# Key-stack copies for the high and middle parts moved from the sync queue to the scalar engine's queue in both attention layers

A Trainium2 kernel in raw Bass, reviewed for correctness before it was run.

## The reference

~~~python
import numpy as np
import jax
import jax.numpy as jnp
def _softmax(x, axis=-1):
    return jax.nn.softmax(x, axis=axis)
def _gelu(x):
    return jax.nn.gelu(x, approximate=True)
def _silu(x):
    return jax.nn.silu(x)
def _sigmoid(x):
    return jax.nn.sigmoid(x)
def _layernorm(x, axis=-1, eps=1e-05):
    m = jnp.mean(x, axis=axis, keepdims=True)
    v = jnp.var(x, axis=axis, keepdims=True)
    return (x - m) / jnp.sqrt(v + eps)
def _scatter_add(tgt, idx, src, axis=0):
    return tgt.at[idx].add(src)
def _segment_sum(src, seg, n):
    return jax.ops.segment_sum(src, seg, n)
kernel_name = 'mk_seq_postln_d2_jaxref_r8_b075c5'
def setup_inputs(seed: int=0):
    np.random.seed(seed)
    _w = jnp.asarray
    def _L0_attn_setup():
        import jax, jax.numpy as jnp
        import numpy as np
        import math
        D_MODEL = 256
        NUM_HEAD = 16
        HEAD_DIM = D_MODEL // NUM_HEAD
        def _trunc_normal(key, shape, std):
            return jax.random.truncated_normal(key, -3.0, 3.0, shape, dtype=jnp.float32) * std
        key = jax.random.key(seed)
        kx, kp, ko = jax.random.split(key, 3)
        b, s = (4, 256)
        x = jax.random.normal(kx, (b, s, D_MODEL), dtype=jnp.float32)
        sigma_p = math.sqrt(2.0 / (D_MODEL + 3 * D_MODEL))
        w_project = _trunc_normal(kp, (3 * D_MODEL, D_MODEL), sigma_p)
        sigma_o = math.sqrt(2.0 / (D_MODEL + D_MODEL))
        w_out = _trunc_normal(ko, (D_MODEL, D_MODEL), sigma_o)
        return {'x': x, 'w_project': w_project, 'w_out': w_out}
    _L0_attn_in = _L0_attn_setup()
    def _L0_ffn_setup():
        import jax, jax.numpy as jnp
        import numpy as np
        HIDDEN = 256
        INTER = 704
        B, S = (2, 256)
        def _ternary(key, shape):
            return jax.random.randint(key, shape, -1, 2).astype(jnp.float32)
        key = jax.random.key(seed)
        ks = jax.random.split(key, 7)
        x = jax.random.normal(ks[0], (B, S, HIDDEN), dtype=jnp.float32)
        gate_w = _ternary(ks[1], (INTER, HIDDEN))
        up_w = _ternary(ks[2], (INTER, HIDDEN))
        down_w = _ternary(ks[3], (HIDDEN, INTER))
        gate_s = jax.random.uniform(ks[4], (INTER,), minval=0.01, maxval=0.1, dtype=jnp.float32)
        up_s = jax.random.uniform(ks[5], (INTER,), minval=0.01, maxval=0.1, dtype=jnp.float32)
        down_s = jax.random.uniform(ks[6], (HIDDEN,), minval=0.01, maxval=0.1, dtype=jnp.float32)
        return {'x': x, 'gate_w': gate_w, 'up_w': up_w, 'down_w': down_w, 'gate_s': gate_s, 'up_s': up_s, 'down_s': down_s}
    _L0_ffn_in = _L0_ffn_setup()
    def _L1_attn_setup():
        import jax, jax.numpy as jnp
        import numpy as np
        HIDDEN = 256
        HEADS = 16
        HEAD_DIM = HIDDEN // HEADS
        key = jax.random.key(seed)
        ks = jax.random.split(key, 9)
        B, S = (2, 256)
        x = jax.random.normal(ks[0], (B, S, HIDDEN), dtype=jnp.float32)
        scale = 1.0 / np.sqrt(HIDDEN)
        Wq = jax.random.normal(ks[1], (HIDDEN, HIDDEN), dtype=jnp.float32) * scale
        Wk = jax.random.normal(ks[2], (HIDDEN, HIDDEN), dtype=jnp.float32) * scale
        Wv = jax.random.normal(ks[3], (HIDDEN, HIDDEN), dtype=jnp.float32) * scale
        Wo = jax.random.normal(ks[4], (HIDDEN, HIDDEN), dtype=jnp.float32) * scale
        bq = jnp.zeros((HIDDEN,), dtype=jnp.float32)
        bk = jnp.zeros((HIDDEN,), dtype=jnp.float32)
        bv = jnp.zeros((HIDDEN,), dtype=jnp.float32)
        bo = jnp.zeros((HIDDEN,), dtype=jnp.float32)
        return {'x': x, 'Wq': Wq, 'bq': bq, 'Wk': Wk, 'bk': bk, 'Wv': Wv, 'bv': bv, 'Wo': Wo, 'bo': bo}
    _L1_attn_in = _L1_attn_setup()
    def _L1_ffn_setup():
        import jax, jax.numpy as jnp
        import numpy as np
        D_MODEL = 256
        D_EXPERT = 1024
        EPS = 1e-08
        def ternary_quant(w):
            scale = jnp.mean(jnp.abs(w)) + EPS
            q = jnp.clip(jnp.round(w / scale), -1.0, 1.0) * scale
            return w + jax.lax.stop_gradient(q - w)
        key = jax.random.key(seed)
        k_x, k_up, k_gate, k_down = jax.random.split(key, 4)
        std_in = 1.0 / np.sqrt(D_MODEL)
        std_exp = 1.0 / np.sqrt(D_EXPERT)
        return {'x': jax.random.normal(k_x, (4, 256, D_MODEL), dtype=jnp.float32), 'W_up': jax.random.normal(k_up, (D_EXPERT, D_MODEL), dtype=jnp.float32) * std_in, 'W_gate': jax.random.normal(k_gate, (D_EXPERT, D_MODEL), dtype=jnp.float32) * std_in, 'W_down': jax.random.normal(k_down, (D_MODEL, D_EXPERT), dtype=jnp.float32) * std_exp}
    _L1_ffn_in = _L1_ffn_setup()
    _d = {'L0_attn_x': _L0_attn_in['x'], 'L0_attn_w_project': _L0_attn_in['w_project'], 'L0_attn_w_out': _L0_attn_in['w_out'], 'L0_ffn_gate_w': _L0_ffn_in['gate_w'], 'L0_ffn_up_w': _L0_ffn_in['up_w'], 'L0_ffn_down_w': _L0_ffn_in['down_w'], 'L0_ffn_gate_s': _L0_ffn_in['gate_s'], 'L0_ffn_up_s': _L0_ffn_in['up_s'], 'L0_ffn_down_s': _L0_ffn_in['down_s'], 'L1_attn_Wq': _L1_attn_in['Wq'], 'L1_attn_bq': _L1_attn_in['bq'], 'L1_attn_Wk': _L1_attn_in['Wk'], 'L1_attn_bk': _L1_attn_in['bk'], 'L1_attn_Wv': _L1_attn_in['Wv'], 'L1_attn_bv': _L1_attn_in['bv'], 'L1_attn_Wo': _L1_attn_in['Wo'], 'L1_attn_bo': _L1_attn_in['bo'], 'L1_ffn_W_up': _L1_ffn_in['W_up'], 'L1_ffn_W_gate': _L1_ffn_in['W_gate'], 'L1_ffn_W_down': _L1_ffn_in['W_down']}
    _x0 = _d['L0_attn_x']
    _d['L0_attn_x'] = jax.random.normal(jax.random.fold_in(jax.random.key(seed), 1), (4, 256, 256), dtype=_x0.dtype)
    del _x0
    return _d
def reference(L0_attn_x, L0_attn_w_project, L0_attn_w_out, L0_ffn_gate_w, L0_ffn_up_w, L0_ffn_down_w, L0_ffn_gate_s, L0_ffn_up_s, L0_ffn_down_s, L1_attn_Wq, L1_attn_bq, L1_attn_Wk, L1_attn_bk, L1_attn_Wv, L1_attn_bv, L1_attn_Wo, L1_attn_bo, L1_ffn_W_up, L1_ffn_W_gate, L1_ffn_W_down):
    def _L0_attn_ref(x, w_project, w_out):
        import jax, jax.numpy as jnp
        import numpy as np
        import math
        D_MODEL = 256
        NUM_HEAD = 16
        HEAD_DIM = D_MODEL // NUM_HEAD
        def _trunc_normal(key, shape, std):
            return jax.random.truncated_normal(key, -3.0, 3.0, shape, dtype=jnp.float32) * std
        b, s, d = x.shape
        qkv = jnp.einsum('bsd,od->bso', x, w_project)
        qkv = qkv.reshape(b, s, 3, NUM_HEAD, HEAD_DIM)
        qkv = jnp.transpose(qkv, (2, 0, 3, 1, 4))
        q, k, v = (qkv[0], qkv[1], qkv[2])
        att = jnp.einsum('bhqd,bhkd->bhqk', q, k) / math.sqrt(HEAD_DIM)
        causal = jnp.triu(jnp.ones((s, s), dtype=bool), k=1)
        att = jnp.where(causal[None, None, :, :], jnp.float32(-1000000000.0), att)
        att = jax.nn.softmax(att, axis=-1)
        out = jnp.einsum('bhqk,bhkd->bhqd', att, v)
        out = jnp.transpose(out, (0, 2, 1, 3)).reshape(b, s, d)
        return jnp.einsum('bsd,od->bso', out, w_out)
    def _L0_ffn_ref(x, gate_w, up_w, down_w, gate_s, up_s, down_s):
        import jax, jax.numpy as jnp
        import numpy as np
        HIDDEN = 256
        INTER = 704
        B, S = (2, 256)
        def _ternary(key, shape):
            return jax.random.randint(key, shape, -1, 2).astype(jnp.float32)
        b, s, h = x.shape
        xf = x.reshape(b * s, h)
        g = jnp.einsum('th,ih->ti', xf, gate_w) * gate_s
        u = jnp.einsum('th,ih->ti', xf, up_w) * up_s
        hdn = jax.nn.silu(g) * u
        out = jnp.einsum('ti,hi->th', hdn, down_w) * down_s
        return out.reshape(b, s, -1)
    def _L1_attn_ref(x, Wq, bq, Wk, bk, Wv, bv, Wo, bo):
        import jax, jax.numpy as jnp
        import numpy as np
        HIDDEN = 256
        HEADS = 16
        HEAD_DIM = HIDDEN // HEADS
        B, S, H = x.shape
        nh, hd = (HEADS, HEAD_DIM)
        q = (x @ Wq.T + bq).reshape(B, S, nh, hd).transpose(0, 2, 1, 3)
        k = (x @ Wk.T + bk).reshape(B, S, nh, hd).transpose(0, 2, 1, 3)
        v = (x @ Wv.T + bv).reshape(B, S, nh, hd).transpose(0, 2, 1, 3)
        scores = jnp.einsum('bhqd,bhkd->bhqk', q, k) / np.sqrt(hd)
        causal = jnp.tril(jnp.ones((S, S), dtype=bool))
        scores = jnp.where(causal[None, None], scores, -jnp.inf)
        probs = jax.nn.softmax(scores, axis=-1)
        attn = jnp.einsum('bhqk,bhkd->bhqd', probs, v)
        y = attn.transpose(0, 2, 1, 3).reshape(B, S, H)
        return y @ Wo.T + bo
    def _L1_ffn_ref(x, W_up, W_gate, W_down):
        import jax, jax.numpy as jnp
        import numpy as np
        D_MODEL = 256
        D_EXPERT = 1024
        EPS = 1e-08
        def ternary_quant(w):
            scale = jnp.mean(jnp.abs(w)) + EPS
            q = jnp.clip(jnp.round(w / scale), -1.0, 1.0) * scale
            return w + jax.lax.stop_gradient(q - w)
        wu = ternary_quant(W_up)
        wg = ternary_quant(W_gate)
        wd = ternary_quant(W_down)
        up = jnp.einsum('bsd,ed->bse', x, wu)
        gate = jnp.einsum('bsd,ed->bse', x, wg)
        hidden = jax.nn.silu(up) * gate
        return jnp.einsum('bse,de->bsd', hidden, wd)
    x = L0_attn_x
    x = _layernorm(x + _L0_attn_ref(x, L0_attn_w_project, L0_attn_w_out), axis=-1)
    x = _layernorm(x + _L0_ffn_ref(x, L0_ffn_gate_w, L0_ffn_up_w, L0_ffn_down_w, L0_ffn_gate_s, L0_ffn_up_s, L0_ffn_down_s), axis=-1)
    x = _layernorm(x + _L1_attn_ref(x, L1_attn_Wq, L1_attn_bq, L1_attn_Wk, L1_attn_bk, L1_attn_Wv, L1_attn_bv, L1_attn_Wo, L1_attn_bo), axis=-1)
    x = _layernorm(x + _L1_ffn_ref(x, L1_ffn_W_up, L1_ffn_W_gate, L1_ffn_W_down), axis=-1)
    return x
_drawn_inputs = setup_inputs
def setup_inputs(seed=0):
    import zlib
    import numpy as np
    out = dict(_drawn_inputs(seed))
    spreads = {'L1_attn_bq': (0.0, 0.418),
     'L1_attn_bk': (0.0, 0.8),
     'L1_attn_bv': (0.0, 0.1),
     'L1_attn_bo': (0.0, 0.1)}
    factors = {}
    for name, (base, spread) in spreads.items():
        noise = np.random.default_rng([zlib.crc32(name.encode()), seed]).standard_normal(out[name].shape)
        drawn = base * np.exp(spread * noise) if base else spread * noise
        out[name] = jnp.asarray(drawn.astype(out[name].dtype))
    for name, factor in factors.items():
        out[name] = (out[name] * factor).astype(out[name].dtype)
    return out
~~~

## The kernel before

This version passed the check below.

Parts that the change does not touch are left out, as marked.

~~~python
from contextlib import ExitStack
import concourse.bass as bass
from concourse import mybir
fp32 = mybir.dt.float32
f32r = mybir.dt.float32r
bf16 = mybir.dt.bfloat16
ALU = mybir.AluOpType
ACT = mybir.ActivationFunctionType
NB, T, D = 4, 256, 256
H, HD = 16, 16
NS = 8
P = 128
KT = D // P
TT = T // P
INTER = 704
MT0 = -(-INTER // P)
EXPERT = 1024
MT1 = EXPERT // P
EPS = 1e-5
QEPS = 1e-8
SC = 1.0 / HD ** 0.5
NEG = -3.0e38
NGI = 4
Q_BLOCKS = (0, 0, 1, 0, 1, 2)
K_BLOCKS = (0, 1, 0, 2, 1, 0)
KP = len(Q_BLOCKS) * HD
PREP0 = 7
PREP1 = 4
TERN = 6
TENSOR_STEPS = """
# ... lines 31 to 45 left out
SCALAR_STEPS = """
    PREPA:000 XPARTS:000 PREPA:001 QK:000 PREPA:002 XPARTS:010 SPLIT:000 PREPA:003 QK:001 SPLIT:001 XPARTS:020 V:000
    PREP0:000 XPARTS:030 V:010 V:020 QK:010 SPLIT:010 QK:011 PREP0:001 SPLIT:011 QK:020 PREP0:002-3 SPLIT:020 QK:021
    MX:000 SPLIT:021 QK:030 ST:000-1 PREP0:004 SPLIT:030 QK:031 PREP0:005 PV:000 ST:002 SPLIT:031 ST:003-5 PV:001
    ST:006 PV:002 MX:010 PREP0:006 ST:007 ST:010 PV:003 ST:011 V:030 ST:012-3 YT:000 MX:020 PV:010 ST:014-5 PV:011
    ST:016 PV:012 ST:017 ST:020-1 PV:013 ST:022 MX:030 ST:023-4 PV:020 YT:010 PV:021 XT:000 ST:025-7 PV:022 ST:030
    GU:000 PV:023 ST:031 XT:010 ST:032 HI:000 ST:033 PV:030 ST:034 YT:020 ST:035 GU:001 PV:031 ST:036 HI:001 PV:032
    ST:037 GU:002 PV:033 HI:002 GU:010 HI:010 YT:030 XT:020 GU:011 PREP1:000-1 GU:012 PREP1:002 XT:100 PREP1:003
    HI:011-2 GU:020-1 HI:020-1 GU:022 QK:100 XT:030 HI:022 QK:101 SPLIT:100-1 XT:110 GU:030-1 HI:030 GU:032 HI:031
    QK:110 HI:032 QK:111 SPLIT:110 TERN:100 XT:120 V:100 SPLIT:111 MX:100 V:110 QK:120 ST:100 XT:130 SPLIT:120
    QK:121 ST:101-2 V:120 SPLIT:121 ST:103 PV:100 ST:104 PV:101 ST:105 QK:130-1 SPLIT:130 PV:102 ST:106-7 SPLIT:131
    TERN:106 PV:103 V:130 MX:110 YT:100 ST:110-4 PV:110-1 MX:120 ST:115-7 ST:120 PV:112 ST:121 PV:113 ST:122 XT:200
    ST:123 TERN:1012 PV:120 ST:124-5 PV:121 ST:126-7 YT:110 PV:122-3 MX:130 ST:130-2 YT:120 ST:133 XT:210 ST:134-5
# ... lines 59 to 62 left out
VECTOR_STEPS = """
# ... lines 64 to 75 left out
GPSIMD_STEPS = """
    SPLIT:000-1 PREP0:000 SPLIT:010 PREP0:001 SPLIT:011 PREP0:002-3 SPLIT:020-1 ST:000-1 PREP0:004 ST:002-3
    PREP0:005 ST:004-5 SPLIT:030 ST:006 PREP0:006 ST:007 ST:010-1 SPLIT:031 ST:012-7 ST:020-1 LN:000 ST:022-7 LN:010
    ST:030-1 HI:000 ST:032-7 HI:001-2 LN:020 LN:100 HI:010 PREP1:000-1 LN:030 HI:011-2 PREP1:002-3 HI:020-2
    SPLIT:100-1 LN:110 LN:120 HI:030-2 SPLIT:110-1 LN:130 TERN:102-3 SPLIT:120 ST:100-2 SPLIT:121 ST:103 TERN:104-5
    ST:104-5 SPLIT:130 ST:106-7 TERN:108-10 SPLIT:131 ST:110-4 TERN:1011 ST:115-7 LN:200 ST:120-7 TERN:1014-16
    LN:210 ST:130-2 TERN:1017 ST:133-5 LN:220 ST:136-7 HI:100-3 HI:110-2 LN:300 HI:113 LN:230 HI:120-3 HI:130-1
    LN:310 HI:132-3 LN:320 LN:330
"""
SYNC_STEPS = """
    QK:000 QK:001 SPLIT:000-1 PREPA:003 MINUS:000-2 SCALES:000 QK:010 SPLIT:010 PREP0:001 SPLIT:011 QK:011 QK:020
    MX:000 PREP0:003 SPLIT:020 QK:021 SPLIT:021 QK:030 MX:010 QK:031 SPLIT:030-1 MX:020 MX:030 PREP0:006 QK:100
    SPLIT:100-1 QK:101 PREP1:003 QK:110 SPLIT:110-1 MX:100 QK:111 SPLIT:120 QK:120 SPLIT:121 QK:121 TERN:105
    QK:130-1 SPLIT:130 MX:110 SPLIT:131 MX:120 TERN:1011 MX:130 LN:300 LN:310 LN:320 LN:330
"""
def steps(text):
    found = []
    for word in text.split():
        kind, at = word.split(":")
        first, _, last = at[2:].partition("-")
        found += [(kind, int(at[0]), int(at[1]), part) for part in range(int(first), int(last or first) + 1)]
    return found
def program(nc, x_nat, x_tr, a0, f0gu, f0dn, gs, us, ds_row, a1, bqk, brow, f1, out):
# ... lines 99 to 102 left out
    for kind in {q[0] for w in walked for q in w}:
        runs = [[q for q in w if q[0] == kind] for w in walked]
        run = max(runs, key=len) if kind in ("LN", "XT") else sorted({q for r in runs for q in r})
        assert all(r == [q for q in run if q in r] for r in runs), kind
        count.update({q: n + 1 for n, q in enumerate(run)})
    def nth(step, l=0, b=0, i=0):
        return count[(step, l, b, i)]
    st_steps = [q for q in order if q[0] == "ST"]
    of_residual = [q for q in dve_order if q[0] in ("O", "D", "LN")]
    assert all(q[1:3] == (2 * p[1] + (p[0] == "D"), p[2]) for p, q in zip(of_residual[::2], of_residual[1::2]))
    def ln_of(step, l, b):
        return nth("LN", 2 * l + (step == "D"), b)
    batches = [(l, b) for l in range(2) for b in range(NB)]
    def users(l, b):
        return [q for q in batches if q < (l, b) and q[1] % 3 == b % 3]
    ctx = ExitStack()
    with ctx:
        def sb(name, shape, dt=fp32):
            return ctx.enter_context(nc.sbuf_tensor(name, shape, dt))
        def sem(name):
            return ctx.enter_context(nc.semaphore(name))
# ... lines 124 to 145 left out
        ds_b = sb("ds_b", [P, D])
        part_of = [[sb(f"{name}_part{n}", [P, 2 * T], bf16) for n in range(3)] for name in "qk"]
        left = [sb(f"{name}_left", [P, 2 * T]) for name in "qk"]
        q_region = sb("q_region", [P, NB * NS, T], f32r)
        q_stacks = q_region[:, :, :].rearrange("p n t -> p (n t)").bitcast(bf16).rearrange("p (n h t) -> p n h t", n=NB, h=H)
        q_stack = [q_stacks[:, n, :, :] for n in range(NB)]
        k_stack = [sb(f"k_stack{n}", [P, H, T], bf16) for n in range(3)]
        v_aug = [sb(f"v_aug{n}", [P, TT, H, 2 * HD]) for n in range(3)]
        masked = sb("masked", [P, 2, T + P], bf16)
# ... lines 155 to 172 left out
        piece, junk, b_row = hf, th, th[1][0:1, :]
        def hidden(l, b, part, kt):
            if l == 0:
                at = MT0 * (2 * (b % 2) + part) + kt
                return q_region[:, at:at + 2, :]
            if b % 2 == 0 or part == 0:
                at = NS * (1 if b % 2 else (3, 0)[part]) + kt
                return q_region[:, at:at + 2, :]
            at = KT * EXPERT + kt % 4 * T
# ... lines 182 to 188 left out
        pairs = [ctx.enter_context(nc.psum_tensor(f"pair{n}", [P, 2, 512], fp32)) for n in range(4)]
# ... lines 190 to 195 left out
        q_stacked = [sem(f"q_stacked{n}") for n in range(NB)]
        k_stacked = [sem(f"k_stacked{n}") for n in range(3)]
        max_rows = sem("max_rows")
        stored = sem("stored")
# ... lines 200 to 214 left out
        tern_done = sem("tern_done")
        qk_mm, v_mm, s_mm, mx_mm, st_mm = (sem(n) for n in ("qk_mm", "v_mm", "s_mm", "mx_mm", "st_mm"))
        pv_mm, ut_mm, yt_mm, o_mm, xt_mm = (sem(n) for n in ("pv_mm", "ut_mm", "yt_mm", "o_mm", "xt_mm"))
        gu_mm, d_mm = sem("gu_mm"), sem("d_mm")
        qk_hi = sem("qk_hi")
        qk_left = sem("qk_left")
        qk_mid = sem("qk_mid")
        qk_lo = sem("qk_lo")
        v_done = sem("v_done")
        max_taken = sem("max_taken")
# ... lines 225 to 246 left out
        pool_own = sem("pool_own")
        def last_reader(step, k):
            kind, l, b, i = step
            n = count[step]
# ... lines 251 to 256 left out
        SINGLE = {"S": 2, "D": 1, "QK": 1, "V": 1, "MX": 1, "PV": 1, "UT": 2, "YT": 1, "O": 1, "XT": 1, "TERN": 1}
        banks_of, before, held, taken = {}, {}, {}, {n: -8 + n for n in range(8)}
        for now, step in enumerate(order):
            kind, choices, mine = step[0], [], []
            if kind in ("ST", "GU"):
                choices = [(2, 3), (4, 5)] + ([(0, 1)] if kind == "GU" else [])
            elif kind in SINGLE and (kind != "TERN" or step[3] % TERN == 1):
                choices = [(n,) for n in (0, 1, 6, 7)]
            for k in range(SINGLE.get(kind, 1) if choices else 0):
# ... lines 266 to 269 left out
            held.update({n: (step, k) for k, c in enumerate(mine) for n in c})
        def place(step, k=0):
            c = banks_of[step][k]
            return pairs[c[0] // 2] if len(c) == 2 else pairs[c[0] // 2][:, c[0] % 2, :]
        def first_keys(a):
            return a.rearrange("p (c t) -> p c t", t=P)[:, 0:3:2, :]
        def xcols(b):
            return slice(b * T, (b + 1) * T)
        raw_a = raw[:, :].rearrange("p (k n) -> p k n", k=KT)
        W0 = MT0 * P
        def part_of_gate_up(k):
            kt, part = k // 2, k % 2
            return slice(part * W0, (part + 1) * W0), slice((2 * kt + part) * W0, (2 * kt + part + 1) * W0)
        def ternary_piece(step_no):
            m, r = step_no // TERN, step_no % TERN - 2
            c = slice(512 * r, 512 * (r + 1))
            return m, c, (gu_hi, gu_lo, dn)[m][:, c]
        block = ctx.enter_context(nc.Block())
        @block.sync
        def _(sp):
            for n, b in enumerate((0, None, 1, None)):
                c = slice(n * D, (n + 1) * D)
                sp.dma_start(raw_a[:, :, c], a0[:, :, c]).then_inc(a0_in[n], 16)
                if b is not None:
                    sp.dma_start(xT_raw[:, :, xcols(b)], x_tr[:, :, xcols(b)]).then_inc(xT_in[b], 16)
            for b in range(2, NB):
                sp.dma_start(xT_raw[:, :, xcols(b)], x_tr[:, :, xcols(b)]).then_inc(xT_in[b], 16)
            sp.dma_start(x[:, :, :], x_nat).then_inc(x_in, 16)
            sp.dma_start(gs_c[:, :], gs).then_inc(scales_in, 16)
            sp.dma_start(us_c[:, :], us).then_inc(scales_in, 16)
            sp.dma_start(ds_b[:, :], ds_row.partition_broadcast(P)).then_inc(scales_in, 16)
            sp.dma_start(qk_bias[:, :], bqk).then_inc(bias_in, 16)
            sp.dma_start(b_row[:, :], brow).then_inc(bias_in, 16)
            for step, l, b, i in sp_order:
                if step == "PREPA" and i == 3:
                    sp.wait_ge(wa0_lo, 4)
                    sp.dma_start(raw[:, 0:2 * W0], f0gu[:, 0, :]).then_inc(raw_in, 16)
                if step == "PREP0" and i == 1:
                    sp.wait_ge(w_lo, 2)
                    sp.dma_start(raw[:, 0:2 * W0], f0gu[:, 1, :]).then_inc(raw_in, 16)
                if step == "PREP0" and i == 3:
                    sp.wait_ge(w_lo, 4)
                    sp.dma_start(raw[:, 0:MT0 * D], f0dn).then_inc(raw_in, 16)
                if step == "PREP0" and i == PREP0 - 1:
                    sp.wait_ge(dn_scaled, 3)
                    sp.dma_start(raw[:, :], a1).then_inc(raw_in, 16)
                if step == "PREP1" and i == PREP1 - 1:
                    sp.wait_ge(w_lo, PREP0 + PREP1)
                    sp.dma_start(raw[:, :], f1[:, 0, :]).then_inc(raw_in, 16)
                if step == "TERN" and i in (TERN - 1, 2 * TERN - 1):
                    m = i // TERN
                    sp.wait_ge(tern_done, 4 * (m + 1))
                    sp.dma_start(raw[:, :], f1[:, m + 1, :]).then_inc(raw_in, 16)
                if step == "MINUS":
                    sp.wait_ge(consts, 1)
                    sp.dma_start(k_stack[i][KP:KP + 2, :, :].rearrange("p h t -> p (h t)"),
                                 minus_ones[:, :]).then_inc(minus_rows, 16)
                if step in ("QK", "SPLIT"):
                    n = (b - l) % NB
                    stack, stacked, blocks = ((q_stack[n], q_stacked[n], Q_BLOCKS),
                                              (k_stack[b % 3], k_stacked[b % 3], K_BLOCKS))[i]
                if step == "QK":
                    if i == 0 and l == 1 and b == 0:
                        sp.wait_ge(st_mm, nth("ST", 0, NB - 1, NS - 1))
                    if i == 0 and l == 1 and b > 0:
                        sp.wait_ge(d_mm, nth("D", 0, NB - 2 if b == 1 else NB - 1))
                    if i == 1 and users(l, b):
                        sp.wait_ge(st_mm, nth("ST", *users(l, b)[-1], NS - 1))
                    sp.wait_ge(qk_hi, nth("QK", l, b, i))
                    for r in range(len(blocks)):
                        if blocks[r] == 0:
                            sp.dma_start(stack[r:KP:len(blocks), :, :].rearrange("p h t -> p (h t)"),
                                         part_of[i][0][:, :]).then_inc(stacked, 16)
                if step == "SPLIT":
                    for n, done in ((1, qk_mid), (2, qk_lo)):
                        sp.wait_ge(done, nth("SPLIT", l, b, i))
                        for r in range(len(blocks)):
                            if blocks[r] == n:
                                sp.dma_start(stack[r:KP:len(blocks), :, :].rearrange("p h t -> p (h t)"),
                                             part_of[i][n][:, :]).then_inc(stacked, 16)
                if step == "SCALES":
                    sp.wait_ge(bias_split, 2)
                    sp.dma_start(b_parts[1:2, :].bitcast(fp32), b_lo[:, :].bitcast(fp32)).then_inc(bias_moved, 16)
                if step == "MX":
                    sp.wait_ge(maxT_done, nth("MX", l, b))
                    sp.dma_start(q_stack[(b - l) % NB][KP:KP + 2, :, :].rearrange("p h t -> p (h t)"),
                                 maxT[:, :]).then_inc(max_rows, 16)
                if step == "LN" and l == 3:
                    sp.wait_ge(ln_done, nth("LN", l, b))
                    sp.dma_start(out[:, TT * b:TT * (b + 1), :], x[:, TT * b:TT * (b + 1), :]).then_inc(stored, 16)
            sp.wait_ge(stored, 16 * NB)
        @block.tensor
        def _(pe):
            def take(step, k=0):
                for reader in sorted((last_reader(*q) for q in before[step][k]), key=lambda r: r[1]):
                    pe.wait_ge(*reader)
                return place(step, k)
            def three(o, w_hi, w_lo, m_hi, m_lo, first, last):
                nc.tensor.matmul(o, w_hi, m_hi, start=first, stop=False)
                nc.tensor.matmul(o, w_hi, m_lo, start=False, stop=False)
                return nc.tensor.matmul(o, w_lo, m_hi, start=False, stop=last)
            def tokens_by_features(o, a_hi, a_lo, base, cols, bias):
                for tt in range(TT):
                    tok = slice(base + tt * P, base + (tt + 1) * P)
                    oo = o[:, tt * D:(tt + 1) * D]
                    for kt in range(KT):
                        last = three(oo, a_hi[:, kt, tok], a_lo[:, kt, tok], wa_hi[:, kt, cols], wa_lo[:, kt, cols],
                                     kt == 0, kt == KT - 1 and bias is None)
                    if bias is not None:
                        last = nc.tensor.matmul(oo, ones_rows[:, :], b_parts[:, bias], start=False, stop=True)
                return last
            for step, l, b, i in order:
                key = (step, l, b, i)
                if step == "QK":
                    if l == 0:
                        pe.wait_ge(wa0_lo, i + 1)
                        pe.wait_ge(xT_done, b + 1)
                    else:
                        pe.wait_ge(w_lo, PREP0 + PREP1)
                        pe.wait_ge(xT_done, NB + nth("XT", 1, b))
                    o = take(key)
                    for j in range(2):
                        c = slice(i * D + j * P, i * D + (j + 1) * P)
                        for kt in range(KT):
                            last = three(o[:, j * T:(j + 1) * T], wa_hi[:, kt, c], wa_lo[:, kt, c],
                                         xT_hi[:, kt, xcols(b)], xT_lo[:, kt, xcols(b)], kt == 0, kt == KT - 1)
                    last.then_inc(qk_mm, 1)
                if step == "V":
                    if l == 0:
                        pe.wait_ge(wa0_lo, 3)
                        pe.wait_ge(xT_done, b + 1)
                    else:
                        pe.wait_ge(w_lo, PREP0 + PREP1)
                        pe.wait_ge(bias_split, 2)
                        pe.wait_ge(bias_moved, 16)
# ... lines 405 to 407 left out
                if step == "S":
                    q, k = q_stack[(b - l) % NB], k_stack[b % 3]
                    if i == 0:
                        pe.wait_ge(q_stacked[(b - l) % NB], 96 * (l + 1))
                        pe.wait_ge(k_stacked[b % 3], 96 * (len(users(l, b)) + 1))
                    for j in range(2):
                        o, h = take(key, j), 2 * i + j
                        nc.tensor.matmul(o[:, 0:T], q[0:KP, h, P:T], k[0:KP, h, :], start=True, stop=True)
                        nc.tensor.matmul(o[:, T:T + P], q[0:KP, h, 0:P], k[0:KP, h, 0:P],
                                         start=True, stop=True).then_inc(s_mm, 1)
                if step == "MX":
# ... lines 419 to 425 left out
                if step == "ST":
                    q, k = q_stack[(b - l) % NB], k_stack[b % 3]
                    if i == 0:
                        pe.wait_ge(max_rows, 16 * nth("MX", l, b))
                        pe.wait_ge(minus_rows, 48)
                    o = take(key)
                    for j in range(2):
                        r, h = slice(0, KP + 2), 2 * i + j
                        nc.tensor.matmul(first_keys(o[:, j, 0:T + P]), k[r, h, 0:P],
                                         q[r, h, :].rearrange("p (c t) -> p c t", t=P), start=True, stop=True)
                        last = nc.tensor.matmul(o[:, j, P:T], k[r, h, P:T], q[r, h, P:T],
                                                start=True, stop=True)
                    last.then_inc(st_mm, 1)
                if step == "PV":
                    pe.wait_ge(probs_done, nth("ST", l, b, 2 * i + 1))
# ... lines 441 to 474 left out
                        pe.wait_ge(wa0_lo, 4)
                    tokens_by_features(take(key), yT_hi, yT_lo, 0, slice(3 * D, 4 * D),
                                       slice(D, 2 * D) if l else None).then_inc(o_mm, 1)
                if step == "XT":
                    pe.wait_ge(ln_done, nth("LN", l, b))
                    o = take(key)
                    for kt in range(KT):
                        for tt in range(TT):
                            last = nc.tensor.transpose(o[:, kt * T + tt * P:kt * T + (tt + 1) * P],
                                                       x[:, TT * b + tt, kt * P:(kt + 1) * P], ident[:, :])
                    last.then_inc(xt_mm, 1)
                if step == "GU":
                    if i == 0:
                        pe.wait_ge(xT_done, NB + nth("XT", 2 * l, b))
                        if b == 0 and l == 0:
                            pe.wait_ge(w_lo, PREP0)
                            pe.wait_ge(w_hi, PREP0)
                        if b == 0 and l == 1:
                            pe.wait_ge(tern_done, 12)
                    o2 = take(key)
                    for part in range(2):
                        for a in range(2):
                            mt = 2 * i + a
                            o = o2[:, part, a * T:(a + 1) * T]
                            for kt in range(KT):
                                x_hi, x_lo = xT_hi[:, kt, xcols(b)], xT_lo[:, kt, xcols(b)]
                                if l == 0:
                                    c = ((kt * 2 + part) * MT0 + mt) * P
                                    last = three(o, gu_hi[:, c:c + P], gu_lo[:, c:c + P], x_hi, x_lo,
                                                 kt == 0, kt == KT - 1)
                                else:
                                    w = (gu_hi, gu_lo)[part]
                                    c = kt * EXPERT + mt * P
                                    nc.tensor.matmul(o, w[:, c:c + P], x_hi, start=(kt == 0), stop=False)
                                    last = nc.tensor.matmul(o, w[:, c:c + P], x_lo, start=False, stop=(kt == KT - 1))
                    last.then_inc(gu_mm, 1)
                if step == "D":
                    nmt = (MT0, MT1)[l]
                    pe.wait_ge(hl_done, nth("HI", l, b, nmt // 2 - 1))
                    o = take(key)
                    for tt in range(TT):
                        tok = slice(tt * P, (tt + 1) * P)
                        oo = o[:, tt * D:(tt + 1) * D]
                        for kt in range(nmt):
                            w = dn[:, kt * D:(kt + 1) * D]
                            h_hi, h_lo = (hidden(l, b, part, kt - kt % 2)[:, kt % 2, tok] for part in range(2))
                            if l == 0:
                                last = three(oo, h_hi, h_lo, w,
                                             dn[:, (MT0 + kt) * D:(MT0 + kt + 1) * D], kt == 0, kt == nmt - 1)
                            else:
                                nc.tensor.matmul(oo, h_hi, w, start=(kt == 0), stop=False)
                                last = nc.tensor.matmul(oo, h_lo, w, start=False, stop=(kt == nmt - 1))
                    last.then_inc(d_mm, 1)
                if step == "TERN" and i % TERN == 1:
                    m = i // TERN
                    pe.wait_ge(abs_done, 4 * (m + 1))
                    nc.tensor.matmul(take(key)[:, 0:4], ones[:, :], abs_sum[:, m, :],
                                     start=True, stop=True).then_inc(sum_mm, 1)
        @block.scalar
        def _(act):
            for step, l, b, i in act_order:
                key = (step, l, b, i)
                if step == "PREPA":
                    c = slice(i * D, (i + 1) * D)
                    act.wait_ge(a0_in[i], 16)
                    nc.scalar.activation(wa_hi[:, :, c], raw_a[:, :, c], ACT.Copy).then_inc(wa0_hi, 1)
                if step == "XPARTS":
                    act.wait_ge(xT_in[b], 16)
                    nc.scalar.activation(xT_hi[:, :, xcols(b)], xT_raw[:, :, xcols(b)], ACT.Copy).then_inc(xT_hi_done, 1)
                if step == "QK":
                    k_ = nth("QK", l, b, i)
                    if k_ > 2:
                        pl, pb = batches[batches.index((l, b)) - 1]
                        if i == 0:
                            act.wait_ge(q_stacked[(pb - pl) % NB], 96 * (pl + 1))
                        else:
                            act.wait_ge(k_stacked[pb % 3], 96 * (len(users(pl, pb)) + 1))
                    if l == 1 and b == 0:
                        act.wait_ge(bias_in, 32)
                    dst = part_of[i][0]
                    act.wait_ge(qk_mm, k_)
                    if l == 0:
                        last = nc.scalar.activation(dst[:, :], place(key)[:, :], ACT.Copy)
                    else:
                        for j in range(2):
                            last = nc.scalar.activation(dst[:, j * T:(j + 1) * T], place(key)[:, j * T:(j + 1) * T],
                                                        ACT.Identity, bias=qk_bias[:, 2 * i + j:2 * i + j + 1])
                    last.then_inc(qk_hi, 1)
                if step == "SPLIT":
                    act.wait_ge(qk_left, nth("SPLIT", l, b, i))
                    nc.scalar.activation(part_of[i][1][:, :], left[i][:, :], ACT.Copy).then_inc(qk_mid, 1)
                if step == "V":
                    act.wait_ge(v_mm, nth("V", l, b))
                    if users(l, b):
                        act.wait_ge(pv_mm, nth("PV", *users(l, b)[-1], NGI - 1))
                    nc.scalar.activation(v_aug[b % 3][:, :, :, 0:HD].rearrange("p t h d -> p (t h) d"),
                                         place(key)[:, :].rearrange("p (th d) -> p th d", d=HD),
                                         ACT.Copy).then_inc(v_done, 1)
                if step == "MX":
                    act.wait_ge(mx_mm, nth("MX", l, b))
                    if nth("MX", l, b) > 1:
                        act.wait_ge(max_rows, 16 * (nth("MX", l, b) - 1))
                    nc.scalar.activation(maxT[:, :], place(key)[0:2 * H, 0:T], ACT.Copy).then_inc(maxT_done, 1)
                if step == "ST":
                    n = nth("ST", l, b, i)
                    act.wait_ge(st_mm, n)
                    if n > 4:
                        _, pl, pb, ps = st_steps[n - 5]
                        act.wait_ge(pv_mm, nth("PV", pl, pb, ps // 2))
                    nc.scalar.activation(probs[(n - 1) % 4][:, :, :], place(key)[:, :, 0:T + P], ACT.Exp,
                                         scale=SC).then_inc(exp_done, 1)
                if step == "PV":
                    act.wait_ge(pv_mm, nth("PV", l, b, i))
                    if i == 0 and (l, b) != (0, 0):
                        act.wait_ge(ut_mm, 2 * nth("UT", *batches[batches.index((l, b)) - 1]))
                    nc.scalar.activation(u_sb[:, i, :], place(key)[:, 0:T], ACT.Copy).then_inc(u_done, 1)
                if step == "YT":
                    act.wait_ge(yt_mm, nth("YT", l, b))
                    nc.scalar.activation(yT_hi[:, :, :], place(key)[:, :].rearrange("p (k t) -> p k t", k=KT),
                                         ACT.Copy).then_inc(yT_hi_done, 1)
                if step == "XT":
                    act.wait_ge(xt_mm, nth("XT", l, b))
                    nc.scalar.activation(xT_hi[:, :, xcols(b)], place(key)[:, :].rearrange("p (k t) -> p k t", k=KT),
                                         ACT.Copy).then_inc(xT_hi_done, 1)
                if step == "GU":
                    n = nth("GU", l, b, i)
                    act.wait_ge(gu_mm, n)
                    if n > 2:
                        act.wait_ge(gated, n - 2)
                    g = place(key)[:, 0, :]
                    if l == 0:
                        if n == 1:
                            act.wait_ge(gains, 2)
                        for a in range(2):
                            mt = 2 * i + a
                            last = nc.scalar.activation(th[n % 2][:, a * T:(a + 1) * T], g[:, a * T:(a + 1) * T],
                                                        ACT.Tanh, scale=half_gs[:, mt:mt + 1])
                    else:
                        last = nc.scalar.activation(th[n % 2][:, :], g, ACT.Tanh, scale=half[:, 0:1])
                    last.then_inc(tanh_done, 1)
                if step == "HI":
                    n = nth("HI", l, b, i)
                    if i == 0 and b < 2:
                        act.wait_ge(st_mm, nth("ST", l, 1 + b, NS - 1))
                    if i == 0 and b >= 2:
                        act.wait_ge(d_mm, nth("D", l, b - 2))
                    act.wait_ge(hf_done, n)
                    nc.scalar.activation(hidden(l, b, 0, 2 * i),
                                         hf[n % 2][:, :].rearrange("p (a t) -> p a t", a=2), ACT.Copy).then_inc(hh_done, 1)
                if step == "PREP0":
                    if i < 4:
                        src, dst = part_of_gate_up(i)
# ... lines 627 to 632 left out
                if step == "PREP1":
# ... lines 634 to 637 left out
                    nc.scalar.activation(wa_hi[:, :, c], raw_a[:, :, c], ACT.Copy).then_inc(w_hi, 1)
                if step == "TERN" and i % TERN == 0:
                    m = i // TERN
                    act.wait_ge(raw_in, 16 * (5 + m))
# ... lines 642 to 648 left out
        @block.vector
        def _(dve):
            links = [0]
            def link(ins):
                links[0] += 1
                ins.then_inc(dve_own, 1)
                dve.wait_ge(dve_own, links[0])
            def residual(step, l, b, gain_ap=None):
                n = ln_of(step, l, b)
                k_ = n % 2
# ... lines 659 to 673 left out
            for step, l, b, i in dve_order:
# ... lines 675 to 695 left out
                if step == "QK":
                    k_ = nth("QK", l, b, i)
                    dve.wait_ge(qk_hi, k_)
                    if k_ > 2:
                        dve.wait_ge(qk_lo, k_ - 2)
                    src, first = place(key), part_of[i][0]
                    if l == 0:
                        last = nc.vector.tensor_tensor(left[i][:, :], src[:, :], first[:, :], ALU.subtract)
# ... lines 704 to 724 left out
                if step == "MX":
                    n = nth("MX", l, b)
                    dve.wait_ge(max_taken, 2 * nth("S", l, b, NS - 1))
                    rm = row_max[b % 2]
                    nc.vector.tensor_copy(max_hl[:, :, 0, :], rm[:, :, :]).then_inc(max_hi, 1)
# ... lines 730 to 732 left out
                if step == "UT":
                    for qt in range(TT):
                        k_ = 2 * nth("UT", l, b) - 1 + qt
                        dve.wait_ge(ut_mm, k_)
                        o = place(key, qt)[:, :].rearrange("p (s j c) -> p j s c", s=NS, j=2)
                        inv = den_inv[:, qt, :].rearrange("p (j s) -> p j s", j=2)
                        nc.vector.reciprocal(inv, o[:, :, :, HD]).then_inc(inv_done, 1)
                        dve.wait_ge(inv_done, k_)
                        nc.vector.tensor_tensor(y[:, qt, :].rearrange("p (j s d) -> p j s d", j=2, s=NS), o[:, :, :, 0:HD],
                                                inv.unsqueeze(3).broadcast_to([P, 2, NS, HD]), ALU.mult).then_inc(y_done, 1)
                if step == "YT":
                    dve.wait_ge(yT_hi_done, nth("YT", l, b))
                    nc.vector.tensor_tensor(yT_lo[:, :, :], place(key)[:, :].rearrange("p (k t) -> p k t", k=KT),
                                            yT_hi[:, :, :].bitcast(fp32), ALU.subtract).then_inc(yT_done, 1)
                if step == "O":
                    dve.wait_ge(o_mm, nth("O", l, b))
                    if l == 0 and b == 0:
                        dve.wait_ge(x_in, 16)
                    residual("O", l, b)
# ... lines 752 to 765 left out
                if step == "GU":
# ... lines 767 to 774 left out
                    nc.vector.tensor_tensor(hf[n % 2][:, :], hf[n % 2][:, :], o[:, 1, :], ALU.mult).then_inc(hf_done, 1)
                if step == "PREP0" and i >= 4:
                    k_ = i - 4
                    dve.wait_ge(raw_in, 16 * 3)
# ... lines 779 to 786 left out
                    ins.then_inc(dn_scaled, 1)
                if step == "TERN" and i % TERN == 1:
                    m = i // TERN
                    c = slice(m, m + 1)
# ... lines 791 to 798 left out
                    ins.then_inc(thresholds, 1)
                if step == "TERN" and i % TERN >= 2:
                    m, c, dst = ternary_piece(i)
                    n = 4 * m + i % TERN - 1
# ... lines 803 to 805 left out
        @block.gpsimd
        def _(pool):
            pool.memset(minus_ones[:, :], -1.0).then_inc(consts, 1)
            pool.memset(ones[:, :], 1.0).then_inc(consts, 1)
# ... lines 810 to 824 left out
            for step, l, b, i in pool_order:
                if step == "SPLIT":
                    pool.wait_ge(qk_mid, nth("SPLIT", l, b, i))
                    pool.tensor_tensor(part_of[i][2][:, :], left[i][:, :], part_of[i][1][:, :],
                                       ALU.subtract).then_inc(qk_lo, 1)
                if step == "ST":
                    n = nth("ST", l, b, i)
# ... lines 832 to 854 left out
                if step == "PREP1":
                    c = slice(i * D, (i + 1) * D)
                    pool.wait_ge(w_hi, PREP0 + i + 1)
                    pool.tensor_tensor(wa_lo[:, :, c], raw_a[:, :, c], wa_hi[:, :, c].bitcast(fp32),
                                       ALU.subtract).then_inc(w_lo, 1)
                if step == "TERN" and i % TERN >= 2:
                    m, c, _ = ternary_piece(i)
                    n = 4 * m + i % TERN - 1
# ... lines 863 to 866 left out
_OUT = (NB, T, D)
def kernel(**inputs):
# ... lines 869 to 871 left out
    a = {k: np.asarray(v) for k, v in inputs.items()}
    def k_major(w):
        n, k = w.shape
        return np.ascontiguousarray(w.T.reshape(k // P, P, n).transpose(1, 0, 2))
    def by_stack(w):
        return w.reshape((2, NS, HD) + w.shape[1:]).swapaxes(1, 2).reshape(w.shape)
    def attention_weights(q, k, v, o):
        return np.concatenate([k_major(by_stack(q)), k_major(by_stack(k)), k_major(v), k_major(o)], axis=2)
    def by_partition(w, tiles):
        padded = np.zeros((tiles * P,) + w.shape[1:], w.dtype)
        padded[:w.shape[0]] = w
# ... lines 883 to 906 left out
    aps = [nc.dram_tensor(k, v.shape, fp32, kind="ExternalInput").ap() for k, v in arrays.items()]
    out = nc.dram_tensor("out", (P, NB * TT, D), fp32, kind="ExternalOutput").ap()
# ... lines 909 to 913 left out
~~~

## The change

The change lets ScalarE issue the copies of the high and middle K parts into `k_stack` itself, straight after it writes each part. SyncE keeps all Q copies and the low K part, so it has fewer copies to issue and fewer waits to sit through. The wait that protects a reused `k_stack` slot moves with the first copy, and a new helper `stack_k` issues the blocks of one part. The total of 96 per batch on each `k_stacked` semaphore is meant to stay the same.

~~~diff
--- before.py
+++ after.py
@@ -332,17 +332,15 @@
                     if i == 0 and l == 1 and b == 0:
                         sp.wait_ge(st_mm, nth("ST", 0, NB - 1, NS - 1))
                     if i == 0 and l == 1 and b > 0:
                         sp.wait_ge(d_mm, nth("D", 0, NB - 2 if b == 1 else NB - 1))
-                    if i == 1 and users(l, b):
-                        sp.wait_ge(st_mm, nth("ST", *users(l, b)[-1], NS - 1))
                     sp.wait_ge(qk_hi, nth("QK", l, b, i))
                     for r in range(len(blocks)):
-                        if blocks[r] == 0:
+                        if blocks[r] == 0 and i == 0:
                             sp.dma_start(stack[r:KP:len(blocks), :, :].rearrange("p h t -> p (h t)"),
                                          part_of[i][0][:, :]).then_inc(stacked, 16)
                 if step == "SPLIT":
-                    for n, done in ((1, qk_mid), (2, qk_lo)):
+                    for n, done in ((1, qk_mid), (2, qk_lo))[i:]:
                         sp.wait_ge(done, nth("SPLIT", l, b, i))
                         for r in range(len(blocks)):
                             if blocks[r] == n:
                                 sp.dma_start(stack[r:KP:len(blocks), :, :].rearrange("p h t -> p (h t)"),
@@ -531,8 +529,13 @@
                     nc.tensor.matmul(take(key)[:, 0:4], ones[:, :], abs_sum[:, m, :],
                                      start=True, stop=True).then_inc(sum_mm, 1)
         @block.scalar
         def _(act):
+            def stack_k(l, b, part):
+                for r in range(len(K_BLOCKS)):
+                    if K_BLOCKS[r] == part:
+                        act.dma_start(k_stack[b % 3][r:KP:len(K_BLOCKS), :, :].rearrange("p h t -> p (h t)"),
+                                      part_of[1][part][:, :]).then_inc(k_stacked[b % 3], 16)
             for step, l, b, i in act_order:
                 key = (step, l, b, i)
                 if step == "PREPA":
                     c = slice(i * D, (i + 1) * D)
@@ -559,11 +562,19 @@
                         for j in range(2):
                             last = nc.scalar.activation(dst[:, j * T:(j + 1) * T], place(key)[:, j * T:(j + 1) * T],
                                                         ACT.Identity, bias=qk_bias[:, 2 * i + j:2 * i + j + 1])
                     last.then_inc(qk_hi, 1)
+                    if i == 1:
+                        if users(l, b):
+                            act.wait_ge(st_mm, nth("ST", *users(l, b)[-1], NS - 1))
+                        act.wait_ge(qk_hi, k_)
+                        stack_k(l, b, 0)
                 if step == "SPLIT":
                     act.wait_ge(qk_left, nth("SPLIT", l, b, i))
                     nc.scalar.activation(part_of[i][1][:, :], left[i][:, :], ACT.Copy).then_inc(qk_mid, 1)
+                    if i == 1:
+                        act.wait_ge(qk_mid, nth("SPLIT", l, b, i))
+                        stack_k(l, b, 1)
                 if step == "V":
                     act.wait_ge(v_mm, nth("V", l, b))
                     if users(l, b):
                         act.wait_ge(pv_mm, nth("PV", *users(l, b)[-1], NGI - 1))
~~~

## The check

The check is the build for the chip, then a run in the instruction-level simulator with its race detector on. The run must end, and the outputs must be finite and agree with the reference within bounds. The ways it can end:

A. it passes
B. a data race: two accesses to the same memory (SBUF, PSUM or DRAM) that nothing orders, a PSUM bank conflict among them
C. a semaphore race: a wait that different increments can meet, or an increment or clear that is not ordered with a wait and can change what the wait sees
D. deadlock or hang: instructions wait on each other for ever, whether the build finds the cycle, the simulator stops, or the run times out
E. NaN or inf turns up in an output or on the way
F. wrong values: finite, but they differ from the reference by more than the check allows
G. a read of memory that was never written or still holds another tile's data, or an access out of bounds
H. the build refuses the kernel: no space, an operand or instruction that the hardware rules do not allow, or a check of the builder such as low-precision accumulation
I. the chip stops the program with an error

## The review, before the run

**Copy counts.** `K_BLOCKS = (0, 1, 0, 2, 1, 0)` gives three blocks of part 0, two of part 1 and one of part 2. ScalarE issues 3 + 2 and SyncE issues 1, because `((1, qk_mid), (2, qk_lo))[i:]` leaves only part 2 for `i == 1`. That is 6 × 16 = 96 per batch, which matches `96 * (len(users(l, b)) + 1)` in the tensor and scalar waits. Every wait asks for the whole total, so the mix of two issuing queues does not make it ambiguous. Q still has all six copies on SyncE.

**Source of the copies.** `act.wait_ge(qk_hi, k_)` and `act.wait_ge(qk_mid, ...)` stand between the activation that writes a part and the copy that reads it. Program order alone would not be enough there. The next write of `part_of[1][0]` or `part_of[1][1]` comes after ScalarE's existing `k_stacked` wait for the previous batch. Safe.

**Low part into a reused slot.** SyncE no longer waits on `st_mm` in `QK` i=1. The order still holds through a chain. ScalarE waits on `st_mm` in `QK` i=1, then runs `SPLIT` i=1 and raises `qk_mid`. GpSimd waits for that and raises `qk_lo`, and SyncE waits for `qk_lo`. No race.

**Rows 96 and 97.** `MINUS` writes `k_stack[i][KP:KP + 2]`, which is disjoint from the moved copies. Shapes, dtypes and numerics are unchanged.

**The moved wait on ScalarE.** This place deserves the least trust. SyncE could afford to stand at `st_mm`, because it does nothing that the ST matmuls need. ScalarE does: it runs the Exp that empties the ST banks. The wait must therefore be checked against `SCALAR_STEPS`.

- For l=0, b=0..2, `users` is empty, so there is no wait.
- For (0,3), `users` is [(0,0)]. ScalarE waits for `st_mm >= nth("ST", 0, 0, 7)`, which is 8.
- ScalarE's order around it is `QK:030 ST:000-1 PREP0:004 SPLIT:030 QK:031 PREP0:005 PV:000 ST:002 ... ST:007`. Only two Exp steps come before `QK:031`.

On TensorE, ST may use only the bank pairs `(2, 3), (4, 5)`. `take(key)` waits for the last reader of the previous holder, and for an ST tile that reader is ScalarE's Exp. After two Exps, ST steps 0 and 1 are drained. Steps 2 and 3 can then fill the two pairs, and `st_mm` reaches 4.

ST step 4 needs a pair back, so it needs the Exp of step 2 or 3. Both stand after `QK:031` in ScalarE's stream. ScalarE waits for 8, TensorE can supply at most 4, and neither moves. No other engine runs these Exps, since all eight `ST:00x` steps are in ScalarE's list. Engine streams run in order, so the later Exp cannot pass the wait.

The old code had the same wait on SyncE at `QK:031`. There ScalarE went on to `ST:002` and beyond, so the count reached 8.

**Other reuses.** `QK:101`, `QK:111` and `QK:121` come after the whole ST run of their previous user in ScalarE's order. `QK:131` waits for `ST:107` with Exps through `ST:105` already issued. The two bank pairs cover the remaining two steps, so the banks allow it. Only (0,3) closes a cycle, but it comes early and lies on every run.

**Anything earlier.** Before `QK:031` no `k_stack` slot is reused. The first three batches are ordered as above, so no race or bad read should show before the stall. The build has no evident objection: plain copies from the ScalarE queue are allowed, and these are cast-free bf16 to bf16.

Chances: A 2%, B 2%, C 2%, D 92%, E 0.5%, F 0.5%, G 0.5%, H 0.5%, I 0%.

Forecast: D

## The result

The version deadlocked.

~~~text
DeadlockException: Deadlock detected!
simulate(): machine quiescent with 45 timeline(s) still parked — deadlock:
  core 0 I-123: parked on SemWait { wait: SyncWait { sync_type: semaphore, id: 157, ant_name: Some("maxT_done"), wait_mode: sem_ge_imm, wait_value: Some(2), wait_reg: None }, receive_overhead_ns: 0 }
  core 0 I-3013: parked on SemWait { wait: SyncWait { sync_type: semaphore, id: 141, ant_name: Some("st_mm"), wait_mode: sem_ge_imm, wait_value: Some(8), wait_reg: None }, receive_overhead_ns: 4 }
  core 0 I-3810: parked on SemWait { wait: SyncWait { sync_type: semaphore, id: 139, ant_name: Some("s_mm"), wait_mode: sem_ge_imm, wait_value: Some(30), wait_reg: None }, receive_overhead_ns: 11 }
  core 0 I-4819: parked on SemWait { wait: SyncWait { sync_type: semaphore, id: 158, ant_name: Some("exp_done"), wait_mode: sem_ge_imm, wait_value: Some(3), wait_reg: None }, receive_overhead_ns: 35 }
  core 0 I-4821: parked on DeviceAcquire { device: Engine { engine: Pool, component: WAIT_STAGE }, role: OTHER, parts: DeviceParts { mask: 65535, mode: 0 } }
  core 0 I-4823: parked on DeviceAcquire { device: Engine { engine: Pool, component: WAIT_STAGE }, role: OTHER, parts: DeviceParts { mask: 65535, mode: 0 } }
  core 0 I-4825: parked on DeviceAcquire { device: Engine { engine: Pool, component: WAIT_STAGE }, role: OTHER, parts: DeviceParts { mask: 65535, mode: 0 } }
  core 0 I-4827: parked on DeviceAcquire { device: Engine { engine: Pool, component: WAIT_STAGE }, role: OTHER, parts: DeviceParts { mask: 65535, mode: 0 } }
  core 0 I-4829: parked on DeviceAcquire { device: Engine { engine: Pool, component: WAIT_STAGE }, role: OTHER, parts: DeviceParts { mask: 65535, mode: 0 } }
  core 0 I-4831: parked on DeviceAcquire { device: Engine { engine: Pool, component: WAIT_STAGE }, role: OTHER, parts: DeviceParts { mask: 65535, mode: 0 } }
  core 0 I-4833: parked on DeviceAcquire { device: Engine { engine: Pool, component: WAIT_STAGE }, role: OTHER, parts: DeviceParts { mask: 65535, mode: 0 } }
  core 0 I-4835: parked on DeviceAcquire { device: Engine { engine: Pool, component: WAIT_STAGE }, role: OTHER, parts: DeviceParts { mask: 65535, mode: 0 } }
  core 0 I-4843: parked on DeviceAcquire { device: Engine { engine: Pool, component: ISSUE_QUEUE }, role: OTHER, parts: DeviceParts { mask: 65535, mode: 0 } }
  core 0 I-505: parked on DeviceAcquire { device: Engine { engine: PE, component: WAIT_STAGE }, role: OTHER, parts: DeviceParts { mask: 65535, mode: 0 } }
  core 0 I-505: parked on SemWait { wai
~~~

## The repair

A later version passed the same check. Against the failing version:

~~~diff
--- before.py
+++ after.py
@@ -327,25 +327,27 @@
                 if step in ("QK", "SPLIT"):
                     n = (b - l) % NB
                     stack, stacked, blocks = ((q_stack[n], q_stacked[n], Q_BLOCKS),
                                               (k_stack[b % 3], k_stacked[b % 3], K_BLOCKS))[i]
                 if step == "QK":
                     if i == 0 and l == 1 and b == 0:
                         sp.wait_ge(st_mm, nth("ST", 0, NB - 1, NS - 1))
                     if i == 0 and l == 1 and b > 0:
                         sp.wait_ge(d_mm, nth("D", 0, NB - 2 if b == 1 else NB - 1))
+                    if i == 1 and users(l, b):
+                        sp.wait_ge(st_mm, nth("ST", *users(l, b)[-1], NS - 1))
                     sp.wait_ge(qk_hi, nth("QK", l, b, i))
                     for r in range(len(blocks)):
-                        if blocks[r] == 0 and i == 0:
+                        if blocks[r] == 0 and (i == 0 or users(l, b)):
                             sp.dma_start(stack[r:KP:len(blocks), :, :].rearrange("p h t -> p (h t)"),
                                          part_of[i][0][:, :]).then_inc(stacked, 16)
                 if step == "SPLIT":
-                    for n, done in ((1, qk_mid), (2, qk_lo))[i:]:
+                    for n, done in ((1, qk_mid), (2, qk_lo))[i if not users(l, b) else 0:]:
                         sp.wait_ge(done, nth("SPLIT", l, b, i))
                         for r in range(len(blocks)):
                             if blocks[r] == n:
                                 sp.dma_start(stack[r:KP:len(blocks), :, :].rearrange("p h t -> p (h t)"),
                                              part_of[i][n][:, :]).then_inc(stacked, 16)
                 if step == "SCALES":
                     sp.wait_ge(bias_split, 2)
                     sp.dma_start(b_parts[1:2, :].bitcast(fp32), b_lo[:, :].bitcast(fp32)).then_inc(bias_moved, 16)
                 if step == "MX":
@@ -557,27 +559,25 @@
                     dst = part_of[i][0]
                     act.wait_ge(qk_mm, k_)
                     if l == 0:
                         last = nc.scalar.activation(dst[:, :], place(key)[:, :], ACT.Copy)
                     else:
                         for j in range(2):
                             last = nc.scalar.activation(dst[:, j * T:(j + 1) * T], place(key)[:, j * T:(j + 1) * T],
                                                         ACT.Identity, bias=qk_bias[:, 2 * i + j:2 * i + j + 1])
                     last.then_inc(qk_hi, 1)
-                    if i == 1:
-                        if users(l, b):
-                            act.wait_ge(st_mm, nth("ST", *users(l, b)[-1], NS - 1))
+                    if i == 1 and not users(l, b):
                         act.wait_ge(qk_hi, k_)
                         stack_k(l, b, 0)
                 if step == "SPLIT":
                     act.wait_ge(qk_left, nth("SPLIT", l, b, i))
                     nc.scalar.activation(part_of[i][1][:, :], left[i][:, :], ACT.Copy).then_inc(qk_mid, 1)
-                    if i == 1:
+                    if i == 1 and not users(l, b):
                         act.wait_ge(qk_mid, nth("SPLIT", l, b, i))
                         stack_k(l, b, 1)
                 if step == "V":
                     act.wait_ge(v_mm, nth("V", l, b))
                     if users(l, b):
                         act.wait_ge(pv_mm, nth("PV", *users(l, b)[-1], NGI - 1))
                     nc.scalar.activation(v_aug[b % 3][:, :, :, 0:HD].rearrange("p t h d -> p (t h) d"),
                                          place(key)[:, :].rearrange("p (th d) -> p th d", d=HD),
                                          ACT.Copy).then_inc(v_done, 1)
~~~

## Which parts matter

Each of these was run through the same check:

- only the part of the repair at lines 566 to 568 (from `if i == 1:`) of the failing version: failed with a data race ("RaceCondition: Single-core race (core 0) / WRITE(k_stack0) without proper synchronization with prior op READ(k_stack0) which is PE instruction #211, but this WRITE is only synchronized with PE instructions through #210. The current op is SDMA packets on HWDGE queue of Activation (qActDynamicHW) engines 0,1,2,3,4,5,6,7,8,9,10,11,12,13,14,15 (#15 on engine 0). / Prior Instruction I-497 :  PE Matmult wait:S[exp_done]>=2 out=[dt.float32@pair2_set:[[1024, 128], [256, 2], [1, 128]]] in=[dt.bfloat16@q_region_set+1536:[[16384, 98], [1, 256]], dt.bfloat16@k_stack")
- the repair without its part at lines 336 to 338 (from `sp.wait_ge(qk_hi, nth("QK", l, b, i))`) of the failing version: failed with a data race ("RaceCondition: Single-core race (core 0) / WRITE(k_stack0) without proper synchronization with prior op READ(k_stack0) which is PE instruction #269, but this WRITE is only synchronized with PE instructions through #260. The current op is SDMA packets on HWDGE queue of SP (qSPDynamicHW) engines 0,1,2,3,4,5,6,7,8,9,10,11,12,13,14,15 (#50 on engine 0). / Prior Instruction I-595 :  PE Matmult wait:S[exp_done]>=6 out=[dt.float32@pair2_set:[[1024, 128], [256, 2], [1, 128]]] in=[dt.bfloat16@q_region_set+3584:[[16384, 98], [1, 256]], dt.bfloat16@k_stack0_set+358")
- the repair without its part at lines 574 to 574 (from `if i == 1:`) of the failing version: failed with a data race ("RaceCondition: Single-core race (core 0) / WRITE(k_stack0) without proper synchronization with prior op READ(k_stack0) which is PE instruction #211, but this WRITE is only synchronized with PE instructions through #210. The current op is SDMA packets on HWDGE queue of Activation (qActDynamicHW) engines 0,1,2,3,4,5,6,7,8,9,10,11,12,13,14,15 (#15 on engine 0). / Prior Instruction I-532 :  PE Matmult wait:S[exp_done]>=2 out=[dt.float32@pair2_set:[[1024, 128], [256, 2], [1, 128]]] in=[dt.bfloat16@q_region_set+1536:[[16384, 98], [1, 256]], dt.bfloat16@k_stack")
- only the part of the repair at lines 336 to 338 (from `sp.wait_ge(qk_hi, nth("QK", l, b, i))`) of the failing version: deadlocked, as before
- only the part of the repair at lines 342 to 342 (from `for n, done in ((1, qk_mid), (2, qk_lo))[i:]:`) of the failing version: deadlocked, as before
- only the part of the repair at lines 574 to 574 (from `if i == 1:`) of the failing version: deadlocked, as before

## Why

**Places in code order.** On ScalarE, the relevant stretch of `SCALAR_STEPS` is `ST:000-1 PREP0:004 SPLIT:030 QK:031 PREP0:005 PV:000 ST:002 SPLIT:031 ST:003-5`. The change put `act.wait_ge(st_mm, nth("ST", *users(l, b)[-1], NS - 1))` inside `QK` with `i == 1`. For (0,3), `users` is [(0,0)], so `QK:031` waits for `st_mm` 8. At that point ScalarE has run only two Exps of batch (0,0). `ST:002` to `ST:007` come later in its stream.

On TensorE, the eight ST steps of (0,0) run in order and raise `st_mm` to 8. Each calls `take(key)` before its matmuls, which waits for the last reader of the bank pair, and only `(2, 3), (4, 5)` are allowed. The race messages fit two pairs in rotation. The matmul reading `q_region` at 1536 is head 6 (1536 / 256), so step 3, and it waits for `exp_done` 2. The one at 3584 is head 14, so step 7, and it waits for 6. Step 4 therefore needs `exp_done` 3.

**Cycle.** ScalarE waits for the ST matmul of step 7. TensorE cannot pass step 4 without the third Exp, which stands after ScalarE's wait. `st_mm` reaches at most 4.

**The message.** I-3013 is parked on `st_mm` 8. ScalarE's own `ST:007` also waits for 8, but it follows seven Exps. I-4819, with the Pool engine queued behind it, is parked on `exp_done` 3, so the third Exp never ran. That leaves the new wait. The `maxT_done` 2 entry fits SyncE at `MX:010`: ScalarE reaches that step only after `QK:031`. It is a consequence, not a cause.

**The repair.**
- Lines 566 to 568 remove the wait and the high-part copies from ScalarE for any batch with a previous user. Alone, this part changes the failure from deadlock to a race. The other three hunks, each alone, still deadlock. The cycle lives here.
- Line 574 stops ScalarE from issuing the middle part into a reused slot. Without it the Activation queue races. `SPLIT:031` follows `ST:002`, so ScalarE has seen step 2 at most, while the reported read is step 3 (head 6).
- Lines 336 to 338 restore SyncE's `st_mm` wait and its three high-part copies. Without them the SP queue races with step 7. `MX:010` orders SyncE only behind ScalarE's `ST:006`.
- Line 342 gives SyncE back the two middle-part copies of reused slots. Without it, by count, 1 + 3 copies give 64 of 96 and the S wait would stay short. Dropping this hunk alone was not run.

With all four, SyncE issues six copies (96) for batches with users. ScalarE and SyncE split 5 + 1 for the others. This cures the cycle: the waiting engine is again SyncE, and ScalarE goes on to `ST:002`. No hunk is idle, though only one holds the deadlock.

**Not settled.** The cut-off entry for I-505 does not show which semaphore TensorE awaited, and `TENSOR_STEPS` is left out; TensorE may have stalled before step 4, which cannot raise `st_mm` above 4. The repair also moves all four layer-1 batches back. Whether returning (0,3) alone would be enough was not run.

## On a chip

It would hang on the chip too: the two waits are unsatisfiable in the kernel's own program order, whatever the timing. The Trainium skill's page "TensorE: Matmul & The Clock Gate" states that ScalarE's queue is strict FIFO, so the later Exp cannot overtake, and "Debugging Trainium Hangs" lists unsatisfiable semaphore waits as a cause of hangs. No chip run is shown.

## The review in hindsight

The review was right, in cause as well as letter. The deciding step was laying the moved wait into `SCALAR_STEPS` with numbers: "Only two Exp steps come before `QK:031`", against two bank pairs and a wait for 8. The tool's `st_mm` 8 and `exp_done` 3 match that count.

One sentence is too broad: SyncE "does nothing that the ST matmuls need". SyncE issues the `MX` copy that `pe.wait_ge(max_rows, 16 * nth("MX", l, b))` waits for. What holds is narrower: for batch (0,0) that copy is `MX:000`, which stands before `QK:031` in `SYNC_STEPS`.

The statement that only (0,3) closes a cycle was argued from ScalarE's order without TensorE's, which is left out. No run tests it, since the stall comes first and the repair moves layer 1 back as well.

## What to carry to other kernels

When a wait moves to another engine, lay it into that engine's own step order and list what the engine still owes after it. If reaching the awaited count needs buffers that only the moved-to engine drains, and it drains them after the wait in its own order, the wait can never be met. When undoing such a move, return the copies and the reuse wait together: here, taking only the wait and the high-part copies off ScalarE turned the deadlock into a race, because the middle-part copies left there were no longer ordered behind all the reads of the slot.
